# A change to a kernel

A Trainium2 kernel in raw Bass for eight cores. Each change is traced through the code before it is run; then its result is given, and at the end why.

## The inputs

From the reference program:

~~~python
kernel_name = 'mk_sandwich_d1_jaxref_1024_1348f0'
def setup_inputs(seed: int = 0):
    np.random.seed(seed)
    _w = jnp.asarray
    def _L0_attn_setup():
        import jax, jax.numpy as jnp
        import numpy as np
        H = 16
        D = 64
        W = 256
        def _sliding_window_attn(q, k, v, S):
            B = q.shape[0]
            C = S // W
            qc = q.reshape(B, H, C, W, D)
            def window(x):
                xp = jnp.pad(x, ((0, 0), (0, 0), (W, W), (0, 0)))
                xr = xp.reshape(B, H, C + 2, W, D)
                return jnp.concatenate([xr[:, :, i:i + C] for i in range(3)], axis=3)
            kc, vc = (window(k), window(v))
            i = jnp.arange(W)[:, None]
            j = jnp.arange(3 * W)[None, :]
            band = jnp.abs(j - W - i) <= W
            kpos = jnp.arange(C)[:, None, None] * W + (j - W)[None]
            valid = band[None] & (kpos >= 0) & (kpos < S)
            scores = jnp.einsum('bhcqd,bhckd->bhcqk', qc, kc)
            scores = jnp.where(valid[None, None], scores, -jnp.inf)
            probs = jax.nn.softmax(scores, axis=-1)
            out = jnp.einsum('bhcqk,bhckd->bhcqd', probs, vc)
            return out.reshape(B, H, S, D)
        key = jax.random.key(seed)
        ks = jax.random.split(key, 7)
        B, S, E = (2, 4096, 1024)
        init = lambda k, shape: jax.random.normal(k, shape, jnp.float32) * 0.02
        return {'hidden_states': jax.random.normal(ks[0], (B, S, E), jnp.float32), 'Wq': init(ks[1], (E, E)), 'bq': init(ks[2], (E,)), 'Wk': init(ks[3], (E, E)), 'bk': init(ks[4], (E,)), 'Wv': init(ks[5], (E, E)), 'bv': init(ks[6], (E,))}
    _L0_attn_in = _L0_attn_setup()
    def _L0_ffn_setup():
        import jax, jax.numpy as jnp
        import numpy as np
        HIDDEN = 1024
        INTER = 4096
        key = jax.random.key(seed)
        k1, k2, k3, k4, k5 = jax.random.split(key, 5)
        hidden_states = jax.random.normal(k1, (4, 2048, HIDDEN), dtype=jnp.float32)
        W1 = jax.random.normal(k2, (HIDDEN, INTER), dtype=jnp.float32) * (1.0 / np.sqrt(HIDDEN))
        b1 = jax.random.normal(k3, (INTER,), dtype=jnp.float32) * 0.02
        W2 = jax.random.normal(k4, (INTER, HIDDEN), dtype=jnp.float32) * (1.0 / np.sqrt(INTER))
        b2 = jax.random.normal(k5, (HIDDEN,), dtype=jnp.float32) * 0.02
        return {'hidden_states': hidden_states, 'W1': W1, 'b1': b1, 'W2': W2, 'b2': b2}
    _L0_ffn_in = _L0_ffn_setup()
    _d = {
        "L0_attn_hidden_states": _L0_attn_in["hidden_states"],
        "L0_attn_Wq": _L0_attn_in["Wq"],
        "L0_attn_bq": _L0_attn_in["bq"],
        "L0_attn_Wk": _L0_attn_in["Wk"],
        "L0_attn_bk": _L0_attn_in["bk"],
        "L0_attn_Wv": _L0_attn_in["Wv"],
        "L0_attn_bv": _L0_attn_in["bv"],
        "L0_ffn_W1": _L0_ffn_in["W1"],
        "L0_ffn_b1": _L0_ffn_in["b1"],
        "L0_ffn_W2": _L0_ffn_in["W2"],
        "L0_ffn_b2": _L0_ffn_in["b2"],
    }
    _x0 = _d["L0_attn_hidden_states"]
    _d["L0_attn_hidden_states"] = jax.random.normal(jax.random.fold_in(jax.random.key(seed), 1), (4, 8192, 1024), dtype=_x0.dtype)
    del _x0
    return _d
~~~

## The kernel

This version passes the check below. Parts that the changes do not touch are left out, as marked.

~~~python
import numpy as np
import ml_dtypes
import concourse.bass as bass
import concourse.mybir as mybir
from concourse.bass_utils import run_bass_kernel_spmd
F32 = mybir.dt.float32
BF16 = mybir.dt.bfloat16
AX = mybir.AxisListType.X
ALU = mybir.AluOpType
ACT = mybir.ActivationFunctionType
E = 1024
H = 16
D = 64
SEQ = 8192
TOK = 4096
HT = TOK + 256
FIRST = 2
NKT = FIRST + HT // 128
NGRP = NKT // 4
NQUAD = TOK // 512
NU = NQUAD * 8
RING = 8
VRING = 12
VW = H * 65
EPS = 1e-5
INTER = 4096
NST = TOK // 512
ARENA = 16512
PAIR_OF = {3: 0, 4: 1, 2: 2, 7: 2, 0: 3, 5: 3, 1: 4, 6: 4}
PAIR_TILES = {0: (3,), 1: (4,), 2: (2, 7), 3: (0, 5), 4: (1, 6)}
MASKED = {0: (384, 512, 0), 1: (0, 128, 128), 2: (256, 512, 0), 3: (0, 256, 0), 4: (128, 384, 0)}
def q_range(t):
    return max(0, t - 4), min(3, t)
def first_key(g, i):
    return max(i, FIRST - 4 * g)
def q_tiles(g):
    return [q for q in range(4 * g - 2, 4 * g + 2) if 0 <= q < 4 * NQUAD]
def ring_runs(tile, n):
    out = []
    done = 0
    while done < n:
        slot = (tile + done) % RING
        run = min(n - done, RING - slot)
        out.append((done * 128, slot * 128, run * 128))
        done += run
    return out
def tiles_of(g):
    return range(max(FIRST, 4 * g), 4 * g + 4)
def halves(name):
    return [("pj", name, 0), ("pj", name, 1)]
def kq(g, c):
    return halves(("k", g, c)) + (halves(("q", g, c)) if q_tiles(g) else [])
def vee(g, half):
    return [p for t in tiles_of(g) for p in halves(("v", t, half))]
BATCHES = [(2, 2), (4, 2), (6, 2)] + [(4 * g, 4) for g in range(2, NGRP)]
BATCH_OF = {t: n for n, (t0, m) in enumerate(BATCHES) for t in range(t0, t0 + m)}
def norm(n):
    t0, m = BATCHES[n]
    tiles = range(t0, t0 + m)
    return ([(kind, t) for t in tiles for kind in ("l0", "l1")] + [("rs", n), ("nm", n)] +
            [(kind, t) for t in tiles for kind in ("ap", "tr")])
def turned(n):
    t0, m = BATCHES[n]
    return [("pt", t, half) for t in range(t0, t0 + m) for half in range(2)]
def prelude():
    return (norm(0) + turned(0) + norm(1) + kq(0, 0) + kq(0, 1) + turned(1) + norm(2) +
            kq(0, 2) + turned(2) + kq(1, 0) + kq(1, 1))
PREP = ("a0", "a1", "am", "ax", "b0", "b1", "bn", "st")
def slot_order():
    first, last = -7, 5 * (NU - 1) + 11
    extra = {s: [] for s in range(first, last)}
    def spread(parts, s0, s1):
        for i, part in enumerate(parts):
            extra[s0 + i * (s1 - s0) // len(parts)].append(part)
    spread(kq(1, 2) + vee(0, 0) + kq(0, 3) + kq(1, 3) + vee(1, 0), -7, 6)
    late = vee(0, 1) + vee(1, 1)
    parts = []
    for c in range(4, 8):
        parts += kq(0, c) + kq(1, c) + late[len(late) * (c - 4) // 8 * 2:len(late) * (c - 3) // 8 * 2]
    spread(parts, 6, 25)
    spread(vee(2, 0) + vee(2, 1), 26, 43)
    for i in range(4):
        extra[-6 + i] += [("l0", 8 + i), ("l1", 8 + i)]
        extra[2 * i].append(("ap", 8 + i))
        extra[3 + 2 * i].append(("tr", 8 + i))
    extra[-2] += [("rs", BATCH_OF[8]), ("nm", BATCH_OF[8])]
    for w in range(NQUAD):
        s0 = 40 * w
        for c in range(8):
            if w > 0:
                k0, k1, q0, q1 = kq(w + 1, c)
                for i, part in enumerate((k0, k1, q0, q1)):
                    extra[s0 + 5 * c - 14 + i].append(part)
        g = w + 2
        if w > 0 and g < NGRP:
            parts = vee(g, 0) + vee(g, 1)
            for i in range(8):
                extra[s0 + 5 + 5 * i].append(parts[2 * i])
                extra[s0 + 6 + 5 * i].insert(0, parts[2 * i + 1])
            lead = 10 if w > 1 else 0
            for i in range(4):
                t = 4 * g + i
                extra[s0 - lead - 26 + 5 * i].append(("l0", t))
                extra[s0 - lead - 25 + 5 * i].append(("l1", t))
                extra[s0 - lead - 9 + 2 * i].append(("ap", t))
                extra[s0 - lead - 7 + 2 * i].append(("tr", t))
            extra[s0 - lead - 10] += [("rs", BATCH_OF[4 * g]), ("nm", BATCH_OF[4 * g])]
    for k in range(4):
        s0 = 245 + 14 * k
        extra[s0 - 2].append(("ld", 0, k))
        for i, step in enumerate(PREP):
            extra[s0 + 4 + (3 * i + 1) // 2].append((step, 0, k))
    for i in range(16):
        extra[50 + 11 * i].append(("cast", i % 2 + 1, i // 2))
    for s, piece in ((270, 6), (273, 7), (288, 4), (290, 5), (292, 0), (294, 2), (308, 1), (309, 3)):
        extra[s].append(("w1", piece))
    for s, piece in ((303, 0), (304, 2), (322, 1), (322, 3)):
        extra[s].append(("w2l", piece))
    spread([p for ci in H_EARLY for p in halves(("h", 0, ci))], 305, last)
    order = []
    for s in range(first, last):
        u, p = divmod(s + 7, 5)
        if u < NU:
            order.append(("S", u, p))
        u, p = divmod(s, 5)
        if 0 <= u < NU:
            order.append(("T", u, p))
        u, r = divmod(s - 7, 5)
        if 0 <= u < NU and r < 4:
            order += [("PV", u, 2 * r), ("PV", u, 2 * r + 1)]
        if s % 5 == 3 and (s + 2) // 5 < NU:
            order.append(("mT", (s + 2) // 5))
        order += extra[s]
    return order
H_EARLY = [24, 25, 26, 27, 28, 29, 30, 31, 16, 17, 18, 19]
H_FIRST = H_EARLY + [20, 21, 22, 23] + [4 * k + i for k in (0, 2, 1, 3) for i in range(4)]
W2_FIRST = [4 * k + i for k in (0, 2, 1, 3, 4, 5, 6, 7) for i in range(4)]
def ffn_order():
    order = []
    for s in range(NST):
        if s > 0:
            order.append(("f1", s - 1, 3))
        for i, ci in enumerate(H_FIRST if s == 0 else range(32)):
            if i >= len(H_EARLY) or s > 0:
                order.append(("h", s, ci))
            if s > 0 and i == 1:
                order.append(("f2", s - 1, 3))
            step_of, m = (i - len(H_EARLY), 5) if s == 0 else (i, 8)
            if s + 1 < NST and step_of >= 0:
                k, r = divmod(step_of, m)
                if r == 0:
                    order.append(("ld", s + 1, k))
                if r == m // 2:
                    order += [(step, s + 1, k) for step in PREP[:4]]
                if r == m - 1:
                    order += [(step, s + 1, k) for step in PREP[4:]]
        if s + 1 < NST:
            order.append(("xt", s + 1))
        for tt in range(4):
            order.append(("w2", s, tt))
            if tt < 3 or s + 1 == NST:
                order += [("f1", s, tt), ("f2", s, tt)]
    return order
def build_program():
    nc = bass.Bass("TRN2", target_bir_lowering=False)
    x_d = nc.dram_tensor("x", [HT, E], F32, kind="ExternalInput")
    wk_d = nc.dram_tensor("wk", [8, 128, E], F32, kind="ExternalInput")
    wq_d = nc.dram_tensor("wq", [8, 128, E], F32, kind="ExternalInput")
    wv_d = nc.dram_tensor("wv", [2, 128, 4096], F32, kind="ExternalInput")
    w1_d = nc.dram_tensor("w1", [8, 128, 4096], F32, kind="ExternalInput")
    w2_d = nc.dram_tensor("w2", [8, 128, 4096], F32, kind="ExternalInput")
    bq_d = nc.dram_tensor("bq", [128, 8], F32, kind="ExternalInput")
    bk_d = nc.dram_tensor("bk", [128, 8], F32, kind="ExternalInput")
    b1_d = nc.dram_tensor("b1", [128, 32], F32, kind="ExternalInput")
    bv_d = nc.dram_tensor("bv", [128, E], F32, kind="ExternalInput")
    b2_d = nc.dram_tensor("b2", [128, E], F32, kind="ExternalInput")
    masks_d = nc.dram_tensor("masks", [128, 512], BF16, kind="ExternalInput")
    ident_d = nc.dram_tensor("ident", [128, 128], BF16, kind="ExternalInput")
    o_d = nc.dram_tensor("o", [TOK, E], F32, kind="ExternalOutput")
    ctx_d = nc.dram_tensor("ctx", [TOK, E], F32, kind="Internal")
    x2_d = nc.dram_tensor("x2", [TOK, E], F32, kind="Internal")
    w1b_d = nc.dram_tensor("w1b", [8, 128, 4096], BF16, kind="Internal")
    w2b_d = nc.dram_tensor("w2b", [8, 128, 4096], BF16, kind="Internal")
    top = ARENA
    def place(name, shape, dtype, at=None):
        nonlocal top
        size = shape[1] * (4 if dtype == F32 else 2)
        if at is None:
            at = top
            top += (size + 31) // 32 * 32
        return nc.alloc_sbuf_tensor_at(name, shape, dtype, offset=at)
    ident = place("ident_sb", [128, 128], BF16)
    ones = place("ones_sb", [128, 128], BF16)
    masks = place("masks_sb", [128, 512], BF16)
    bk = place("bk_sb", [128, 8], F32)
    bq = place("bq_sb", [128, 8], F32)
    bqs = place("bqs_sb", [128, 8], F32)
    b1 = place("b1_sb", [128, 32], F32)
    b2 = place("b2_sb", [128, E], F32)
    eps = place("eps_sb", [128, 1], F32)
    st = place("st_sb", [128, 48], F32)
    mv = place("mv_sb", [128, 8], F32)
    lv = place("lv_sb", [128, 4], F32)
    rs = place("rs_sb", [128, 4], F32)
    nm = place("nm_sb", [128, 4], F32)
    neg = place("neg_sb", [128, 48], F32)
    rl = place("rl_sb", [128, 8], F32)
    pst = place("pst_sb", [128, 36], F32)
# ... lines 209 to 223 left out
    wv = place("wv_sb", [128, 8192], BF16, r1 + 32768)
    xnT = [place(f"xnT_sb{i}", [128, 4096], BF16, at) for i, at in enumerate((r1 + 49152, r1 + 57344, rh))]
    kT = place("kT_sb", [128, 8 * RING * 128], BF16, r2)
    qT = place("qT_sb", [128, 8 * RING * 128], BF16, r2 + 16384)
# ... lines 228 to 234 left out
    xn = [place(f"xn_sb{i}", [128, E], BF16, r4 + 16384 + 2048 * i) for i in range(4)]
    mh = [place(f"mh_sb{i}", [128, 512], BF16, r5 + 10240 + 1024 * i) for i in range(2)]
    w1 = place("w1_sb", [128, 32768], BF16, r1)
    w2a = place("w2a_sb", [128, 24576], BF16, r2)
# ... lines 239 to 247 left out
    def x_of(t):
        return xe[t - 4] if 4 <= t < 8 else x_sb[t % 4]
    def h_of(ci):
        return hb[:, ci * 512:ci * 512 + 512] if ci < 16 else ha[:, (ci - 16) * 512:(ci - 15) * 512]
    def w2_of(ic):
        return w2a[:, ic * 1024:ic * 1024 + 1024] if ic < 24 else w2b[:, (ic - 24) * 1024:(ic - 23) * 1024]
    ps = nc.alloc_psum_tensor("ps", [128, 4096], F32)
# ... lines 255 to 260 left out
    sem = nc.alloc_semaphore
    s_const = sem("const_loaded")
    s_wk = [sem(f"wk_loaded{c}") for c in range(8)]
    s_wq = [sem(f"wq_loaded{c}") for c in range(8)]
    s_wv = [sem(f"wv_loaded{c}") for c in range(2)]
    s_set = sem("constants_set")
    s_x = [sem(f"x_loaded{i}") for i in range(4)]
    s_xe = [sem(f"x_early_loaded{i}") for i in range(4)]
# ... lines 269 to 285 left out
    s_neg = sem("negmax")
    s_mh = sem("negmax_split")
    s_T = sem("scoresT_filled")
    s_ex = sem("exp_done")
# ... lines 290 to 323 left out
    pre = prelude()
    order = pre + slot_order()
    forder = ffn_order()
    use, filled, emptied = {}, {}, {}
    n_a = n_v = 0
    for it in order:
        name = it[1] if it[0] == "pj" else it if it[0] == "mT" else None
        if name is None:
            continue
        if name not in use:
            use[name] = len(use)
        if it[0] == "mT" or it[2] == 1:
            filled[name] = len(filled) + 1
            if name[0] == "v":
# ... lines 338 to 344 left out
    for it in forder:
# ... lines 346 to 348 left out
    h_user = {n: name for name, n in h_no.items()}
    h_last = {s: max(n for it, n in h_no.items() if it[1] == s) + 1 for s in range(NST)}
    def pair_no(u, p):
        return 5 * u + p + 1
    def prep_no(s, k):
        return 4 * s + k
    def turned_x(g):
        return [(s_ta, 4 * g + 2), (s_tv, 4 * g + 2)] if g < 2 else [
            (s_xt[g % 3][i], 16 * (g // 3 + g % 3 // 2)) for i in range(4)]
    def turn_view(t, half):
        g, i = divmod(t, 4)
        return xnT[g][:].rearrange("p (c t) -> p c t", c=8)[:, 4 * half:4 * half + 4, 128 * i:128 * i + 128]
    def turn_bank(t, half):
        n = t % 2 * 2 + half
        return ps[:, 512 * n:512 * n + 512]
    def x_loaded(t):
        if 4 <= t < 8:
            return s_xe[t - 4], 16
        return s_x[t % 4], 16 * max(1, t // 4 - (1 if t % 4 < FIRST else 0))
    def tensor_program(pe):
        pe.wait_ge(s_const, 16 * 5)
        pe.wait_ge(s_set, 5)
        for it in order:
            kind = it[0]
            if kind == "S":
# ... lines 374 to 383 left out
                for qt, (col, ks, n) in work:
                    for hd in range(2):
                        rows = slice(64 * hd, 64 * hd + 64)
                        qs = (j * RING + qt % RING) * 128
                        mm = pe.matmul(ps_S[:, 512 * hd + col:512 * hd + col + n],
                                       qT[rows, qs:qs + 128],
                                       kT[rows, j * RING * 128 + ks:j * RING * 128 + ks + n],
                                       start=True, stop=True)
                        if first and pair_no(u, p) > 1:
                            mm._wait_ge(s_mx, pair_no(u, p) - 1)
                        first = False
# ... lines 395 to 405 left out
            elif kind == "mT":
# ... lines 407 to 409 left out
                for i in range(4):
                    mm = pe.matmul(ps_J[n % 2][:, 128 * i:128 * i + 128],
                                   mh[u % 2][:, 128 * i:128 * i + 128], ident[:], start=True, stop=True)
                    if i == 0:
                        mm._wait_ge(s_mh, 2 * u + 2)
                mm.then_inc(s_pj, 1)
            elif kind == "T":
# ... lines 417 to 419 left out
                for hd in range(2):
                    rows = slice(64 * hd, 64 * hd + 64)
                    mm = pe.matmul(ps_T[:, 512 * hd:512 * hd + 512], ones[rows, :], mT[u % 2][rows, :],
                                   start=True, stop=False)
                    if hd == 0 and pair_no(u, p) > 1:
                        mm._wait_ge(s_ex, pair_no(u, p) - 1)
                tiles = [t for t in PAIR_TILES[p] if 4 * g + t >= FIRST]
# ... lines 427 to 436 left out
            elif kind == "PV":
# ... lines 438 to 441 left out
                if k == 0:
                    pe.wait_ge(*emptied[("v", 4 * g + 7, 1 if j >= 4 else 0)])
                if qi == 0 and u > 0:
                    pe.wait_ge(s_cx, 2 * u + hd - 1)
                first = first_key(g, qi)
                for t in range(first, qi + 5):
                    col = (2 * PAIR_OF[t] + hd) * 512 + 128 * qi
                    vs = (4 * g + t) % VRING * VW + 65 * head
                    mm = pe.matmul(ps_V[hd][:, 65 * qi:65 * qi + 65], pT[u % 2][:, col:col + 128],
                                   v_sb[:, vs:vs + 65], start=(t == first), stop=(t == qi + 4))
                    if t == first and k == 0:
                        mm._wait_ge(s_mk, 5 * (u + 1))
                mm.then_inc(s_PV, 1)
            elif kind == "pj":
# ... lines 456 to 481 left out
                for e8 in range(4 * half, 4 * half + 4):
# ... lines 483 to 487 left out
                    else:
# ... lines 489 to 493 left out
                        mm = pe.matmul(out[:, 0:m], w[:, c * 1024 + e8 * 128:c * 1024 + e8 * 128 + 128],
                                       xnT[g % 3][:, e8 * 512 + a:e8 * 512 + a + m],
                                       start=(e8 == 0), stop=(e8 == 7))
                    if e8 == 0 and n >= 2:
                        mm._wait_ge(*emptied[user[n - 2]])
                if half == 1:
# ... lines 500 to 502 left out
        for it in forder:
            kind, s = it[0], it[1]
            if kind == "h":
                ci = it[2]
                n = h_no[it]
                if s == 0 and ci % 4 == 0:
                    pe.wait_ge(s_w1[ci // 4], 16)
                if s > 0 and ci == 0:
                    pe.wait_ge(s_x2t, 64 * (s + 1))
                for e8 in range(8):
                    mm = pe.matmul(ps_h[n % 4], w1[:, ci * 1024 + e8 * 128:ci * 1024 + e8 * 128 + 128],
                                   x2T[:, e8 * 512:e8 * 512 + 512], start=(e8 == 0), stop=(e8 == 7))
                    if e8 == 0 and n >= 4:
                        mm._wait_ge(*h_done[h_user[n - 4]])
                mm.then_inc(s_h, 1)
            elif kind == "w2":
# ... lines 519 to 527 left out
                ics = W2_FIRST if s == 0 else range(32)
                for i, ic in enumerate(ics):
                    if n == 0 and i % 4 == 0:
                        pe.wait_ge(s_w2[ic // 4], 16)
                    for eh in range(2):
                        mm = pe.matmul(ps_f[n % 2][:, 512 * eh:512 * eh + 512],
                                       h_of(ic)[:, tt * 128:tt * 128 + 128],
                                       w2_of(ic)[:, eh * 512:eh * 512 + 512],
                                       start=(i == 0), stop=(i == 31))
                        if tt == 0 and eh == 0:
                            mm._wait_ge(*h_done[("h", s, ic)])
                mm.then_inc(s_w, 1)
    def vector_program(v):
        v.memset(ones[:], 1.0).then_inc(s_set, 1)
        v.memset(eps[:], EPS).then_inc(s_set, 1)
        v.memset(mh[0][:], 0.0).then_inc(s_set, 1)
        v.memset(mh[1][:], 0.0).then_inc(s_set, 1)
        v.memset(v_sb[:].rearrange("p (s d) -> p s d", d=65)[:, :, 64:65], 1.0).then_inc(s_set, 1)
        def prepare(it):
            kind, s, k = it
            n = prep_no(s, k)
            xt = x2[n % 2]
            if kind == "a0":
                v.bn_stats(pst[:, 0:6], cl[:, 0:512])._wait_ge(s_cl, 16 * (n + 1)).then_inc(s_p1, 1)
            elif kind == "a1":
                v.bn_stats(pst[:, 6:12], cl[:, 512:1024])._wait_ge(s_cl, 16 * (n + 1)).then_inc(s_p1, 1)
                v.bn_aggr(pmv[:, 0:2], pst[:, 0:12])._wait_ge(s_p1, 4 * n + 2).then_inc(s_p2, 1)
            elif kind == "am":
                v.scalar_tensor_tensor(nma[:, n:n + 1], pmv[:, 0:1], -1.0, prs[:, 0:1],
                                       op0=ALU.mult, op1=ALU.mult)._wait_ge(s_p4, 2 * n + 1).then_inc(s_p5, 1)
            elif kind == "ax":
                v.wait_ge(s_x2[n % 2], 16 * (n // 2 + 1))
                v.scalar_tensor_tensor(xt[:], cl[:], prs[:, 0:1], xt[:],
                                       op0=ALU.mult, op1=ALU.add)._wait_ge(s_p4, 2 * n + 1).then_inc(s_xa, 1)
            elif kind == "b0":
                v.bn_stats(pst[:, 12:18], xt[:, 0:512])._wait_ge(s_xa, n + 1).then_inc(s_p1, 1)
            elif kind == "b1":
                v.bn_stats(pst[:, 18:24], xt[:, 512:1024])._wait_ge(s_xa, n + 1).then_inc(s_p1, 1)
                v.bn_aggr(pmv[:, 2:4], pst[:, 12:24])._wait_ge(s_p1, 4 * n + 4).then_inc(s_p2, 1)
            elif kind == "bn":
                v.scalar_tensor_tensor(pnm[:, 1:2], pmv[:, 2:3], -1.0, prs[:, 1:2],
                                       op0=ALU.mult, op1=ALU.mult)._wait_ge(s_p4, 2 * n + 2).then_inc(s_p5, 1)
        for it in order:
            kind = it[0]
            if kind == "l0":
                t = it[1]
                i = t % 4
                if t >= 6:
                    v.wait_ge(s_mv, t - 5)
                v.bn_stats(st[:, 12 * i:12 * i + 6], x_of(t)[:, 0:512])._wait_ge(*x_loaded(t)).then_inc(s_ln, 1)
            elif kind == "l1":
                t = it[1]
                i = t % 4
                v.bn_stats(st[:, 12 * i + 6:12 * i + 12], x_of(t)[:, 512:1024])._wait_ge(*x_loaded(t)).then_inc(s_ln, 1)
                if t >= 6:
                    v.wait_ge(s_ap, t - 5)
                v.bn_aggr(mv[:, 2 * i:2 * i + 2], st[:, 12 * i:12 * i + 12])._wait_ge(
                    s_ln, 2 * t - 2).then_inc(s_mv, 1)
            elif kind == "nm":
                n = it[1]
                t0, m = BATCHES[n]
                i = t0 % 4
                v.scalar_tensor_tensor(nm[:, i:i + m], mv[:].rearrange("p (i two) -> p i two", two=2)[:, i:i + m, 0],
                                       -1.0, rs[:, i:i + m], op0=ALU.mult, op1=ALU.mult)._wait_ge(
                    s_rs, n + 1).then_inc(s_nm, 1)
                if n == 1:
                    v.tensor_scalar_mul(bqs[:], bq[:], 0.125)._wait_ge(s_const, 16 * 5).then_inc(s_set, 1)
            elif kind == "pt" and it[2] == 1:
                t = it[1]
                v.tensor_copy(turn_view(t, 1), turn_bank(t, 1).rearrange("p (c t) -> p c t", c=4))._wait_ge(
                    s_pt, 2 * t - 2).then_inc(s_tv, 1)
            elif kind == "S":
                u, p = it[1], it[2]
                g = u // 8
                nb = neg[:, 24 * (u % 2):24 * (u % 2) + 24]
                if p < 4:
                    n = 128 * (4 - first_key(g, p) + p)
                    v.reduce_max(nb[:, 2 * p:2 * p + 2], ps_S.rearrange("p (h k) -> p h k", h=2)[:, :, 0:n],
                                 axis=AX, negate=True)._wait_ge(s_S, pair_no(u, p)).then_inc(s_mx, 1)
                else:
                    v.reduce_max(nb[:, 8:16].rearrange("p (q h) -> p h q", h=2),
                                 ps_S.rearrange("p (h q k) -> p h q k", h=2, q=4),
                                 axis=AX, negate=True)._wait_ge(s_S, pair_no(u, p)).then_inc(s_mx, 1)
                    v.tensor_tensor(nb[:, 16:24], nb[:, 0:8], nb[:, 8:16], op=ALU.min)._wait_ge(
                        s_mx, pair_no(u, p)).then_inc(s_neg, 1)
                    view = mh[u % 2][:].rearrange("p (q h c) -> p q h c", q=4, h=2)
                    both = nb[:, 16:24].rearrange("p (q h) -> p q h", h=2)
                    v.tensor_copy(view[:, :, :, 0], both)._wait_ge(s_neg, u + 1).then_inc(s_mh, 1)
                    v.scalar_tensor_tensor(view[:, :, :, 1], both, 1.0, view[:, :, :, 0], op0=ALU.mult,
                                           op1=ALU.subtract)._wait_ge(s_mh, 2 * u + 1).then_inc(s_mh, 1)
            elif kind == "PV" and it[2] % 4 == 3:
                u, hd = it[1], it[2] // 4
                n = 2 * u + hd
                pv = ps_V[hd].rearrange("p (q d) -> p q d", d=65)
                r4_ = rl[:, 4 * hd:4 * hd + 4]
                if n >= 2:
                    v.wait_ge(s_cx, n - 1)
                v.reciprocal(r4_, pv[:, :, 64])._wait_ge(s_PV, 8 * u + 4 * hd + 4).then_inc(s_rl, 1)
                if hd == 0 and u >= 3:
                    v.wait_ge(s_cd[u % 3], 16 * (u // 3))
                v.tensor_tensor(cx[u % 3][:].rearrange("p (q d) -> p q d", d=128)[:, :, 64 * hd:64 * hd + 64],
                                pv[:, :, 0:64], r4_.unsqueeze(2).to_broadcast([128, 4, 64]),
                                op=ALU.mult)._wait_ge(s_rl, n + 1).then_inc(s_cx, 1)
            elif kind == "pj" and it[2] == 1 and it[1][0] == "v":
                name = it[1]
                t, hv = name[1], name[2]
                if t == FIRST and hv == 0:
                    v.wait_ge(s_bv, 16)
                slot = v_sb[:, t % VRING * VW:t % VRING * VW + VW]
                v.tensor_tensor(slot[:, 520 * hv:520 * hv + 520].rearrange("p (h d) -> p h d", d=65)[:, :, 0:64],
                                ps_J[use[name] % 2].rearrange("p (h d) -> p h d", d=64),
                                bv[:, 512 * hv:512 * hv + 512].rearrange("p (h d) -> p h d", d=64),
                                op=ALU.add)._wait_ge(s_pj, filled[name]).then_inc(s_jv, 1)
            elif kind in PREP:
                prepare(it)
        v.wait_ge(s_PV, 8 * NU)
        v.wait_ge(s_b2, 16)
        for it in forder:
            kind, s = it[0], it[1]
            if kind in PREP:
                prepare(it)
            elif kind == "h" and h_no[it] % 2:
                ci = it[2]
                n = h_no[it]
                v.tensor_scalar(h_of(ci), ps_h[n % 4], b1[:, ci:ci + 1], 0.0,
                                op0=ALU.add, op1=ALU.max)._wait_ge(s_h, n + 1).then_inc(s_hv, 1)
            elif kind == "f1":
                n = 4 * s + it[2]
                f = f_sb[n % 2]
                if n >= 2:
                    v.wait_ge(s_out[n % 2], 16 * (n // 2))
                v.tensor_tensor(f[:], ps_f[n % 2], b2[:], op=ALU.add)._wait_ge(s_w, n + 1).then_inc(s_f0, 1)
                v.bn_stats(pst[:, 24:30], f[:, 0:512])._wait_ge(s_f0, n + 1).then_inc(s_f1, 1)
                v.bn_stats(pst[:, 30:36], f[:, 512:1024]).then_inc(s_f1, 1)
                v.bn_aggr(pmv[:, 4:6], pst[:, 24:36])._wait_ge(s_f1, 2 * n + 2).then_inc(s_f2, 1)
            elif kind == "f2":
                n = 4 * s + it[2]
                f = f_sb[n % 2]
                v.scalar_tensor_tensor(pnm[:, 2:3], pmv[:, 4:5], -1.0, prs[:, 2:3],
                                       op0=ALU.mult, op1=ALU.mult)._wait_ge(s_f4, n + 1).then_inc(s_f5, 1)
                v.tensor_tensor(fnm[:, n % 2:n % 2 + 1], pnm[:, 2:3], nma[:, n:n + 1], op=ALU.add)._wait_ge(
                    s_f5, 2 * n + 1).then_inc(s_f5, 1)
                v.scalar_tensor_tensor(f[:], f[:], prs[:, 2:3], xo[:], op0=ALU.mult, op1=ALU.add)._wait_ge(
                    s_xo, 16 * (n + 1)).then_inc(s_f6, 1)
    def scalar_program(a):
        a.wait_ge(s_set, 2)
        def prepare(it):
            kind, s, k = it
            n = prep_no(s, k)
            if kind in ("a1", "b1"):
                i = 0 if kind == "a1" else 1
                m = 2 * n + i
                a.activation(plv[:, i:i + 1], pmv[:, 2 * i + 1:2 * i + 2], ACT.Ln, bias=eps[:, 0:1])._wait_ge(
                    s_p2, m + 1).then_inc(s_p3, 1)
                a.activation(prs[:, i:i + 1], plv[:, i:i + 1], ACT.Exp, scale=-0.5)._wait_ge(
                    s_p3, m + 1).then_inc(s_p4, 1)
            elif kind == "bn":
                if s > 1:
                    a.wait_ge(s_x2t, 64 * s)
                a.activation(xn2[k][:], x2[n % 2][:], ACT.Identity, bias=pnm[:, 1:2], scale=prs[:, 1:2])._wait_ge(
                    s_p5, 2 * n + 2).then_inc(s_xb, 1)
        for it in order:
            kind = it[0]
            if kind == "rs":
                n = it[1]
                t0, m = BATCHES[n]
                i = t0 % 4
                a.activation(lv[:, i:i + m], mv[:].rearrange("p (i two) -> p i two", two=2)[:, i:i + m, 1], ACT.Ln,
                             bias=eps[:, 0:1])._wait_ge(s_mv, t0 + m - 2).then_inc(s_lv, 1)
                a.activation(rs[:, i:i + m], lv[:, i:i + m], ACT.Exp, scale=-0.5)._wait_ge(
                    s_lv, n + 1).then_inc(s_rs, 1)
            elif kind == "ap":
                t = it[1]
                i = t % 4
                if 6 <= t < 12:
                    a.wait_ge(s_pt, 2 * (t - 4) - 2)
                elif t >= 12:
                    a.wait_ge(*turned_x(t // 4 - 1)[i])
                a.activation(xn[i][:], x_of(t)[:], ACT.Identity, bias=nm[:, i:i + 1], scale=rs[:, i:i + 1])._wait_ge(
                    s_nm, BATCH_OF[t] + 1).then_inc(s_ap, 1)
            elif kind == "pt" and it[2] == 0:
                t = it[1]
                a.copy(turn_view(t, 0), turn_bank(t, 0).rearrange("p (c t) -> p c t", c=4))._wait_ge(
                    s_pt, 2 * t - 3).then_inc(s_ta, 1)
            elif kind == "mT":
                u = it[1]
                a.copy(mT[u % 2][:], ps_J[use[it] % 2])._wait_ge(s_pj, filled[it]).then_inc(s_ja, 1)
            elif kind == "T":
                u, p = it[1], it[2]
                if p == 0 and u >= 2:
                    a.wait_ge(s_PV, 8 * (u - 1))
                a.activation(pT[u % 2][:, 1024 * p:1024 * p + 1024], ps_T, ACT.Exp)._wait_ge(
                    s_T, pair_no(u, p)).then_inc(s_ex, 1)
            elif kind == "pj" and it[2] == 1 and it[1][0] in ("k", "q"):
                name = it[1]
                g, c = name[1], name[2]
                out = ps_J[use[name] % 2]
                if name == ("k", 0, 0):
                    a.wait_ge(s_const, 16 * 5)
                    a.wait_ge(s_set, 6)
                if name[0] == "k":
                    t0, m = tiles_of(g)[0], 128 * len(tiles_of(g))
                    ks = (c * RING + t0 % RING) * 128
                    a.activation(kT[:, ks:ks + m], out[:, 0:m], ACT.Identity, bias=bk[:, c:c + 1])._wait_ge(
                        s_pj, filled[name]).then_inc(s_ja, 1)
                else:
                    qts = q_tiles(g)
                    a.wait_ge(s_pj, filled[name])
                    runs = ring_runs(qts[0], len(qts))
                    for col, qs, m in runs:
                        ev = a.activation(qT[:, c * RING * 128 + qs:c * RING * 128 + qs + m], out[:, col:col + m],
                                          ACT.Identity, bias=bqs[:, c:c + 1], scale=0.125)
                    ev.then_inc(s_ja, 1)
            elif kind == "pj" and it[2] == 1 and it[1][0] == "h":
                name = it[1]
                ci = name[2]
                a.activation(h_of(ci), ps_J[use[name] % 2], ACT.Relu, bias=b1[:, ci:ci + 1])._wait_ge(
                    s_pj, filled[name]).then_inc(s_ja, 1)
            elif kind in PREP:
                prepare(it)
        a.wait_ge(s_PV, 8 * NU)
        for it in forder:
            kind, s = it[0], it[1]
            if kind in PREP:
                prepare(it)
            elif kind == "h" and h_no[it] % 2 == 0:
                ci = it[2]
                n = h_no[it]
                a.activation(h_of(ci), ps_h[n % 4], ACT.Relu, bias=b1[:, ci:ci + 1])._wait_ge(
                    s_h, n + 1).then_inc(s_ha, 1)
            elif kind == "f2":
                n = 4 * s + it[2]
                a.activation(plv[:, 2:3], pmv[:, 5:6], ACT.Ln, bias=eps[:, 0:1])._wait_ge(s_f2, n + 1).then_inc(s_f3, 1)
                a.activation(prs[:, 2:3], plv[:, 2:3], ACT.Exp, scale=-0.5)._wait_ge(s_f3, n + 1).then_inc(s_f4, 1)
                a.wait_ge(s_f5, 2 * n + 2)
                a.activation(f_sb[n % 2][:], f_sb[n % 2][:], ACT.Identity, bias=fnm[:, n % 2:n % 2 + 1])._wait_ge(
                    s_f6, n + 1).then_inc(s_f7, 1)
    def pool_program(g):
        def load_kq(c):
            g.dma_start(wk[:, 1024 * c:1024 * c + 1024], wk_d[c, :, :]).then_inc(s_wk[c], 16)
            g.dma_start(wq[:, 1024 * c:1024 * c + 1024], wq_d[c, :, :]).then_inc(s_wq[c], 16)
        def load_v(c):
            g.dma_start(wv[:, 4096 * c:4096 * c + 4096], wv_d[c, :, :]).then_inc(s_wv[c], 16)
        load_kq(0)
        for i in range(2, 4):
            g.wait_ge(s_x[i], 16)
        load_kq(1)
        load_kq(2)
        for i in range(4):
            g.wait_ge(s_xe[i], 16)
        load_v(0)
        load_kq(3)
        load_kq(4)
        load_v(1)
        for c in range(5, 8):
            load_kq(c)
        g.wait_ge(s_const, 16 * 5)
        w1_free = [("k", 8, 3), ("k", 8, 7), ("q", 8, 3), ("q", 8, 7), ("v", NKT - 1, 0), ("v", NKT - 1, 1),
                   ("q", 6, 7), ("q", 7, 7)]
        w2_free = {0: 59, 2: 59, 1: 63, 3: 63}
        for it in order:
            if it[0] == "T":
                u, p = it[1], it[2]
                a, b, m = MASKED[p]
                part = pT[u % 2][:, 1024 * p:1024 * p + 1024].rearrange("p (h q) -> p h q", h=2)[:, :, a:b]
                mask = masks[:].rearrange("p (h q) -> p h q", h=2)[:, :, m:m + b - a]
                g.tensor_tensor(part, part, mask, op=ALU.mult)._wait_ge(s_ex, pair_no(u, p)).then_inc(s_mk, 1)
            elif it[0] == "cast":
                k = it[2]
                src, dst, done = (w1_d, w1b_d, s_c1) if it[1] == 1 else (w2_d, w2b_d, s_c2)
                g.dma_start(dst[k, :, :], src[k, :, :]).then_inc(done[k], 16)
            elif it[0] == "w1":
                k = it[1]
                g.wait_ge(s_c1[k], 16)
                g.wait_ge(s_pj, filled[w1_free[k]])
                g.dma_start(w1[:, 4096 * k:4096 * k + 4096], w1b_d[k, :, :]).then_inc(s_w1[k], 16)
            elif it[0] == "w2l":
                k = it[1]
                g.wait_ge(s_c2[k], 16)
                g.wait_ge(s_T, pair_no(w2_free[k], 4))
                g.dma_start(w2a[:, 4096 * k:4096 * k + 4096], w2b_d[k, :, :]).then_inc(s_w2[k], 16)
        for k in range(4, 8):
            g.wait_ge(s_c2[k], 16)
        g.wait_ge(s_PV, 8 * NU)
        g.dma_start(w2a[:, 16384:20480], w2b_d[4, :, :]).then_inc(s_w2[4], 16)
        g.dma_start(w2b[:, 0:4096], w2b_d[6, :, :]).then_inc(s_w2[6], 16)
        g.dma_start(w2b[:, 4096:8192], w2b_d[7, :, :]).then_inc(s_w2[7], 16)
        for i in range(3):
            g.wait_ge(s_cd[i], 16 * ((NU - 1 - i) // 3 + 1))
        g.dma_start(w2a[:, 20480:24576], w2b_d[5, :, :]).then_inc(s_w2[5], 16)
    def sync_program(sp):
        def load_x(t):
            sp.dma_start(x_of(t)[:], x_d[128 * (t - FIRST):128 * (t - FIRST) + 128, :]).then_inc(x_loaded(t)[0], 16)
        for t in range(FIRST, 4):
            load_x(t)
        for dst, src in ((bk, bk_d), (bq, bq_d), (ident, ident_d), (masks, masks_d), (b1, b1_d)):
            sp.dma_start(dst[:], src[:, :]).then_inc(s_const, 16)
        for t in range(4, 10):
            load_x(t)
        def load(s, k):
            n = prep_no(s, k)
            if n == 0:
                sp.wait_ge(s_ap, NKT - FIRST)
                for g in range(NGRP - 3, NGRP):
                    for need in turned_x(g):
                        sp.wait_ge(*need)
            if n >= 2:
                sp.wait_ge(s_xs[n % 2], 16 * (n // 2))
                sp.wait_ge(s_xb, n - 1)
# ... lines 837 to 843 left out
        def save(s, k):
            n = prep_no(s, k)
            sp.dma_start(x2_d[128 * n:128 * n + 128, :], x2[n % 2][:])._wait_ge(s_xa, n + 1).then_inc(s_xs[n % 2], 16)
        def turn(s, k):
            n = prep_no(s, k)
            sp.dma_start_transpose(x2T[:].rearrange("p (c t) -> p c t", c=8)[:, :, 128 * k:128 * k + 128],
                                   xn2[k][:])._wait_ge(s_xb, n + 1).then_inc(s_x2t, 16)
        for it in order:
            kind = it[0]
            if kind == "tr":
                t = it[1]
                i, g = t % 4, t // 4
                if i == 0 and g >= 3:
                    sp.wait_ge(s_pj, max(filled[("q", g - 3, 7)], filled[("v", 4 * (g - 3) + 3, 1)]))
                if t >= 8:
# ... lines 859 to 868 left out
                if t == 11:
                    sp.dma_start(b2[:], b2_d[:, :]).then_inc(s_b2, 16)
            elif kind == "PV" and it[2] == 7:
                u = it[1]
                g, j = divmod(u, 8)
                sp.dma_start(ctx_d[512 * g:512 * g + 512, 128 * j:128 * j + 128].rearrange("(q p) c -> p q c", p=128),
                             cx[u % 3][:].rearrange("p (q c) -> p q c", q=4))._wait_ge(
                    s_cx, 2 * u + 2).then_inc(s_cd[u % 3], 16)
            elif kind == "ld":
                load(it[1], it[2])
            elif kind == "st":
                save(it[1], it[2])
                turn(it[1], it[2])
        for it in forder:
            kind, s = it[0], it[1]
            if kind == "ld":
                load(s, it[2])
            elif kind == "st":
# ... lines 887 to 904 left out
        for i in range(2):
            sp.wait_ge(s_out[i], 16 * 2 * NST)
    with nc.Block() as block:
        block.sync(sync_program)
# ... lines 909 to 913 left out
_NC_CACHE = {}
def _get_nc():
    if "nc" not in _NC_CACHE:
        _NC_CACHE["nc"] = build_program()
    return _NC_CACHE["nc"]
def _blocks(w, n_out):
    rows, cols = w.shape
    return np.ascontiguousarray(
        w.reshape(rows // 128, 128, cols // n_out, n_out).transpose(2, 1, 0, 3).reshape(cols // n_out, 128, -1))
def kernel(L0_attn_hidden_states, L0_attn_Wq, L0_attn_bq, L0_attn_Wk, L0_attn_bk,
# ... lines 924 to 941 left out
    for c in range(8):
        b, h = c // 2, c % 2
        xs = np.ascontiguousarray(x[b, :HT] if h == 0 else x[b, SEQ - HT:][::-1])
        in_maps.append({
            "x": xs, "wq": wq_l, "wk": wk_l, "wv": wv_l, "w1": w1_l, "w2": w2_l,
            "bq": bq_l, "bk": bk_l, "bv": bv_l, "b1": b1_l, "b2": b2_l,
            "masks": masks, "ident": ident,
        })
# ... lines 950 to 958 left out
~~~

## The check

Each version is built for the chip and then run in the instruction-level simulator with its race detector on. The run must end, and the outputs must be finite and agree with the reference within bounds. A version can fail by a data race, a semaphore race, a deadlock, NaN or inf, wrong values, a read of memory that it has not written, or a refusal by the build. The simulator fills memory that was never written with NaN and refuses most reads of bytes that still belong to an earlier tile. The race detector takes semaphore waits and drains, with what follows from them, as order. Queue order serves between TensorE's matmuls and transposes, except in the row-tile case below; on another engine it does not order a compute instruction's write after an earlier compute instruction's read, whatever the distance. It also counts as data races, when nothing orders them, two engines on one PSUM bank and 32-partition quadrant, reads included; two matmuls from different row tiles of one tiling mode into one bank and quadrant; and two Pool instructions in which different Q7 cores both read or both write the same 16 partitions, the cores being counted from each operand's start partition. A wait on an engine's compute instruction covers its earlier compute instructions. Most reads of SBUF or PSUM bytes last written under another tensor's name are refused, padding included.

## Change 1, to the kernel above

~~~diff
--- before.py
+++ after.py
@@ -112,6 +112,7 @@
             extra[s0 + 4 + (3 * i + 1) // 2].append((step, 0, k))
     for i in range(16):
         extra[50 + 11 * i].append(("cast", i % 2 + 1, i // 2))
+    extra[311].append(("ld", 1, 0))
     for s, piece in ((270, 6), (273, 7), (288, 4), (290, 5), (292, 0), (294, 2), (308, 1), (309, 3)):
         extra[s].append(("w1", piece))
     for s, piece in ((303, 0), (304, 2), (322, 1), (322, 3)):
@@ -128,9 +129,9 @@
         u, r = divmod(s - 7, 5)
         if 0 <= u < NU and r < 4:
             order += [("PV", u, 2 * r), ("PV", u, 2 * r + 1)]
+        order += extra[s]
         if s % 5 == 3 and (s + 2) // 5 < NU:
             order.append(("mT", (s + 2) // 5))
-        order += extra[s]
     return order
 H_EARLY = [24, 25, 26, 27, 28, 29, 30, 31, 16, 17, 18, 19]
 H_FIRST = H_EARLY + [20, 21, 22, 23] + [4 * k + i for k in (0, 2, 1, 3) for i in range(4)]
@@ -148,10 +149,10 @@
             step_of, m = (i - len(H_EARLY), 5) if s == 0 else (i, 8)
             if s + 1 < NST and step_of >= 0:
                 k, r = divmod(step_of, m)
-                if r == 0:
-                    order.append(("ld", s + 1, k))
                 if r == m // 2:
                     order += [(step, s + 1, k) for step in PREP[:4]]
+                    if k < 3 or s + 2 < NST:
+                        order.append(("ld", s + 1 + (k + 1) // 4, (k + 1) % 4))
                 if r == m - 1:
                     order += [(step, s + 1, k) for step in PREP[4:]]
         if s + 1 < NST:
@@ -590,8 +591,6 @@
                 v.scalar_tensor_tensor(nm[:, i:i + m], mv[:].rearrange("p (i two) -> p i two", two=2)[:, i:i + m, 0],
                                        -1.0, rs[:, i:i + m], op0=ALU.mult, op1=ALU.mult)._wait_ge(
                     s_rs, n + 1).then_inc(s_nm, 1)
-                if n == 1:
-                    v.tensor_scalar_mul(bqs[:], bq[:], 0.125)._wait_ge(s_const, 16 * 5).then_inc(s_set, 1)
             elif kind == "pt" and it[2] == 1:
                 t = it[1]
                 v.tensor_copy(turn_view(t, 1), turn_bank(t, 1).rearrange("p (c t) -> p c t", c=4))._wait_ge(
@@ -613,8 +612,6 @@
                     view = mh[u % 2][:].rearrange("p (q h c) -> p q h c", q=4, h=2)
                     both = nb[:, 16:24].rearrange("p (q h) -> p q h", h=2)
                     v.tensor_copy(view[:, :, :, 0], both)._wait_ge(s_neg, u + 1).then_inc(s_mh, 1)
-                    v.scalar_tensor_tensor(view[:, :, :, 1], both, 1.0, view[:, :, :, 0], op0=ALU.mult,
-                                           op1=ALU.subtract)._wait_ge(s_mh, 2 * u + 1).then_inc(s_mh, 1)
             elif kind == "PV" and it[2] % 4 == 3:
                 u, hd = it[1], it[2] // 4
                 n = 2 * u + hd
@@ -723,7 +720,8 @@
                 g, c = name[1], name[2]
                 out = ps_J[use[name] % 2]
                 if name == ("k", 0, 0):
-                    a.wait_ge(s_const, 16 * 5)
+                    a.activation(bqs[:], bq[:], ACT.Copy, scale=0.125)._wait_ge(s_const, 16 * 5).then_inc(s_set, 1)
+                if name == ("q", 0, 0):
                     a.wait_ge(s_set, 6)
                 if name[0] == "k":
                     t0, m = tiles_of(g)[0], 128 * len(tiles_of(g))
@@ -786,6 +784,12 @@
                    ("q", 6, 7), ("q", 7, 7)]
         w2_free = {0: 59, 2: 59, 1: 63, 3: 63}
         for it in order:
+            if it[0] == "S" and it[2] == 4:
+                u = it[1]
+                both = neg[:, 24 * (u % 2) + 16:24 * (u % 2) + 24].rearrange("p (q h) -> p q h", h=2)
+                view = mh[u % 2][:].rearrange("p (q h c) -> p q h c", q=4, h=2)
+                g.tensor_tensor(view[:, :, :, 1], both, view[:, :, :, 0], op=ALU.subtract)._wait_ge(
+                    s_mh, 2 * u + 1).then_inc(s_mh, 1)
             if it[0] == "T":
                 u, p = it[1], it[2]
                 a, b, m = MASKED[p]
~~~

### Trace

**Step 1. Hunks in order.**
- `extra[311].append(("ld", 1, 0))`: the load for n = prep_no(1,0) = 4 moves into the attention phase (cl, x2[0], `s_cl`, `s_x2`).
- `order += extra[s]` moves above the `mT` append. This affects the ps_J bank numbering (`use`), `filled`, `emptied` and the PE and ACT orders.
- `ffn_order`: each `ld` is issued half a step early, after `PREP[:4]`, for the next n.
- DVE loses the `bqs` multiply and the `s_set` increment that went with it.
- DVE loses the second `s_mh` increment, the low part of mh.
- ACT gains an activation Copy that writes bqs. The wait `s_set >= 6` moves to `("q", 0, 0)`.
- Pool gains a subtract into `view[:, :, :, 1]` of mh that increments `s_mh`.

**Step 2. The early load.** Does n = 4 wait on something issued later on the same queue? The `st` steps sit at s0 + 15, which is slots 260, 274, 288 and 302 for k = 0..3. Slot 311 is after all four. `sp.wait_ge(s_xs[n % 2], 16 * (n // 2))` needs 32 on s_xs[0], from saves 0 and 2; `s_xb >= 3` needs prep 2. Both are issued before slot 311. The rest of `load`, which guards cl and the ctx read, is left out, so nothing more can be settled there.

**Step 3. The `ld` items in ffn_order.** With k = 0 the item is `("ld", s+1, 1)`; with k = 3 it is `("ld", s+2, 0)`, skipped when s + 2 = NST. Numbers 5, 6, 7, 8, ... each appear once, and 4 comes from slot 311. Load n+1 now precedes save n on the sync queue. It needs save n-1 and `s_xb >= n`, which is prep n-1; both were issued earlier. No cycle shows in the printed waits.

**Step 4. bqs on ACT.** The Copy activation waits `s_const` 80, so bq is loaded. It has an immediate scale and no pointer bias. Can its increment stand in for a DVE memset in PE's `s_set >= 5`? ACT reaches `("k", 0, 0)` only after `rs` 0, which waits on `s_mv`, and DVE increments that after its five memsets. The sixth count is therefore always ACT's. The first reader of bqs is the q evacuation of `("q", 0, 0)`, which waits for 6. This closes; the k evacuation needs only bk, covered by the `s_const` wait just before it.

**Step 5. The subtract on Pool.** Operands are neg (fp32) and mh (bf16), all SBUF and starting at partition 0; no PSUM is touched. Pool waits `s_mh >= 2u+1`, which comes from DVE's copy, after `s_neg`. That covers both inputs and the initial memset.

Can DVE's copy for u+1 raise `s_mh` to 2u+2 in place of Pool? That copy needs S(u+1,4), at slot 5u+2. PE issues mT(u) at slot 5u-2 and waits there for 2u+2, so S(u+1,4) follows Pool's increment. At u = 0: copy gives 1, Pool gives 2, mT(0) passes, and only then can the copy for u = 1 occur. Overwrites of neg and mh two units later run through the same chain.

Can Pool's queue hold this subtract back for ever? Before slot 5u-3 it has T items of earlier slots, and DMA waits such as piece 0 at slot 292 on k(8,3), filled at slot 282, or w2l 0 at slot 303 on T(59,4) at slot 299. All are produced earlier than mT(u) at slot 5u-2. No cycle from this hunk.

**Step 6. Extras before `mT`: a steady slot.** For w ≥ 2, kq(w+1,c) occupies slots 40w + 5c - 14 + i, residues 1, 2, 3, 4 modulo 5. The q half 0 lies at residue 3, where mT lies too. Previously mT came before q half 0; now the order is q half 0 (number n), mT (n+1), q half 1. mT waits for n-1, the k projection, whose half 1 was at residue 2. With only one open projection the two banks suffice. This place closes.

**Step 7. Is there a slot where two projections are open when mT comes?** Take `spread(vee(2, 0) + vee(2, 1), 26, 43)`: tiles 8..11, two heads-halves, two parts each, 16 parts. Part i goes to 26 + 17i//16 = 26 + i. It is appended before the w loop. For w = 1, c = 0, kq(2,0) goes to 40 - 14 + i, slots 26, 27, 28, 29; q_tiles(2) = 6..9, so q exists.

- Slot 26: v(8,0) half 0, k(2,0) half 0.
- Slot 27: v(8,0) half 1, k(2,0) half 1.
- Slot 28: v(9,0) half 0, q(2,0) half 0, and 28 % 5 = 3, so mT(6).
- Slot 29: v(9,0) half 1, q(2,0) half 1.

Before the change slot 28 ran mT(6), v(9,0), q(2,0): call these m, m+1, m+2, and q waits only for mT, which ACT copies out. After it, v(9,0) is m, q(2,0) is m+1 and mT(6) is m+2. mT(6) therefore has the same bank, `ps_J[n % 2]`, as v(9,0), whose accumulation is still open.

**Step 8. What mT(6) does there.** `emptied` for v(9,0) is a count raised by the DVE add, which waits `s_pj` for `filled[("v", 9, 0)]`. That increment comes from half 1, at slot 29, behind mT(6) on PE's in-order queue. The projection code guards reuse with `mm._wait_ge(*emptied[user[n - 2]])`. The matching guard for mT would be in the left-out lines 407-409, which cannot be read here. If present, as a bank taken in rotation needs, PE waits for DVE, DVE waits for PE's half 1, and nothing moves. If absent, on a chip mT's `start=True` matmuls overwrite the open sum in v(9,0)'s bank, and the four outputs with the copy conflict with the v sum: a wrong V tile or a bank conflict.

**Step 9. Earlier slots.** Slots -7 to 25 place projections one after another with halves adjacent in the list, and `late` is cut at even indices. At most one is open at any mT, so slot 28 is the first trouble. The pattern recurs: slot 33, where parts i = 7 (half 1) and q(2,1) half 0 lie, has only one open after the v half closes; slot 38 has i = 12, a half 0, plus q half 0, and repeats the fault.

**Step 10. Forecast.** The bqs move, the Pool subtract and the early loads close on the printed lines. The reordered mT does not: at slot 28 it takes the bank of a projection whose second half is queued behind it, on every schedule. With the bank guard this is a circular wait between PE and DVE. A deadlock is expected; another failure is the lesser alternative, should the unseen guard not exist.

Verdict before the run: it deadlocks (chance of passing: 4 in 100).

### Result

The version deadlocked.

~~~text
DeadlockException: Deadlock detected!
simulate(): machine quiescent with 21 timeline(s) still parked — deadlock:
  core 0 I-147: parked on SemWait { wait: SyncWait { sync_type: semaphore, id: 163, ant_name: Some("ctx_scaled"), wait_mode: sem_ge_imm, wait_value: Some(10), wait_reg: None }, receive_overhead_ns: 0 }
  core 0 I-15041: parked on SemWait { wait: SyncWait { sync_type: semaphore, id: 154, ant_name: Some("scores_filled"), wait_mode: sem_ge_imm, wait_value: Some(37), wait_reg: None }, receive_overhead_ns: 7 }
  core 0 I-16843: parked on SemWait { wait: SyncWait { sync_type: semaphore, id: 151, ant_name: Some("pj_filled"), wait_mode: sem_ge_imm, wait_value: Some(54), wait_reg: None }, receive_overhead_ns: 8 }
  core 0 I-2269: parked on SemWait { wait: SyncWait { sync_type: semaphore, id: 153, ant_name: Some("pj_emptied_by_vector"), wait_mode: sem_ge_imm, wait_value: Some(14), wait_reg: None }, receive_overhead_ns: 12 }
  core 0 I-714: parked on SemWait { wait: SyncWait { sync_type: semaphore, id: 159, ant_name: Some("exp_done"), wait_mode: sem_ge_imm, wait_value: Some(30), wait_reg: None }, receive_overhead_ns: 35 }
[cut]
~~~

## Trying a fix

Steps 7 and 8 found it: `pj_emptied_by_vector` 14 is v(9,0), ACT's `pj_filled` 54 is mT(6), and DVE's `scores_filled` 37 is S(7,1), queued before that add. The repair must issue mT before the slot's extras; this order cures slots 28 and 38 together. The message is cut.

~~~diff
--- before.py
+++ after.py
@@ -130,7 +130,7 @@
         if 0 <= u < NU and r < 4:
             order += [("PV", u, 2 * r), ("PV", u, 2 * r + 1)]
-        order += extra[s]
         if s % 5 == 3 and (s + 2) // 5 < NU:
             order.append(("mT", (s + 2) // 5))
+        order += extra[s]
     return order
 H_EARLY = [24, 25, 26, 27, 28, 29, 30, 31, 16, 17, 18, 19]
~~~

At slot 28, mT(6) again takes its bank before v(9,0) and q(2,0) open, so its reuse guard needs only work already issued. The Pool subtract, the ACT copy and the earlier loads stay. Their printed counts close: S(u+1,4) follows mT(u), so `s_mh` cannot be overtaken. The main risk is the load's left-out waits around `cl`, now reached half a step earlier; the attention-phase loads already follow that pattern. Chance of passing: 86 in 100.

The patched version passed the check.

The run confirms that issuing `mT` before its slot's extras removes the deadlock, and that the rest of the change passes together; the patched version was not run on a chip. The patch cures the fault, since no `mT` now takes a bank with its closing half queued behind it. It gives up one part of the change, extras ahead of `mT` in a slot. The "must" in the try is too strong: a schedule that keeps the extras first would also avoid this wait if v(9,0) closed before mT(6) takes its bank, and likewise at slot 38. The other hunks were not tested alone.

## Why change 1 failed

The rule that decides the case comes from the code and the message: a wait on an in-order queue must not need work that stands behind it on the same queue.

Before the change, `mT` came ahead of its slot's extras. The spread over slots 26 to 43 was there too, but the bank that mT(6) took belonged to a v projection that had closed one slot earlier. A chip would hang too, since PE's matmuls run in program order.

The trace in hindsight. The forecast was right, and steps 7 and 8 decided it. Step 8 rested on left-out lines 407-409 for the bank guard. The message settles that doubt: the parked wait on `pj_emptied_by_vector` shows that the guard exists, and the alternative of an overwritten sum or a bank conflict falls away. Step 2's left-out part of `load` stays unseen; the patched version passed with the early load in place.

To carry over. When items that rotate through two PSUM banks are reordered on the PE queue, list in each slot the accumulations still open, and check that no later item takes a bank whose closing half is queued behind it.
